# A change to a kernel

A Trainium2 kernel in Tile for eight cores. Each change is traced through the code before it is run; then its result is given, and at the end why.

## The reference

~~~python
import numpy as np
import jax
import jax.numpy as jnp
def _softmax(x, axis=-1):
    return jax.nn.softmax(x, axis=axis)
def _gelu(x):
    return jax.nn.gelu(x, approximate=True)
def _silu(x):
    return jax.nn.silu(x)
def _sigmoid(x):
    return jax.nn.sigmoid(x)
def _layernorm(x, axis=-1, eps=1e-05):
    m = jnp.mean(x, axis=axis, keepdims=True)
    v = jnp.var(x, axis=axis, keepdims=True)
    return (x - m) / jnp.sqrt(v + eps)
def _scatter_add(tgt, idx, src, axis=0):
    return tgt.at[idx].add(src)
def _segment_sum(src, seg, n):
    return jax.ops.segment_sum(src, seg, n)
kernel_name = 'mk_xattn_ffn_d1_seqx_r8_90b915'
def setup_float32(seed: int=0):
    np.random.seed(seed)
    _w = jnp.asarray
    def _rec_inputs():
        import jax
        import jax.numpy as jnp
        _rk = jax.random.key(0)
        x = 7.22e-05 + 1 * jax.random.normal(jax.random.fold_in(_rk, 1), (2, 512, 128), jnp.float32)
        _lenS = 512 - jax.random.randint(jax.random.fold_in(_rk, 7), (2,), 0, max(1, 512 // 4) + 1, jnp.int32)
        _lenS2 = 77 - jax.random.randint(jax.random.fold_in(_rk, 8), (2,), 0, max(1, 77 // 4) + 1, jnp.int32)
        _ctx_1024P = jax.random.normal(jax.random.fold_in(_rk, 11), (2, 16, 128), jnp.float32)
        _ctx_1024c = jax.random.dirichlet(jax.random.fold_in(_rk, 511), 0.3 * jnp.ones((16,), jnp.float32), (2, 77))
        _ctx_1024t = jnp.einsum('bsk,bkd->bsd', _ctx_1024c, _ctx_1024P)
        _ctx_1024t = _ctx_1024t * jax.lax.rsqrt(jnp.mean(jnp.square(_ctx_1024t)) + 1e-12) * 0.953939
        ctx_1024 = 4.13588e-05 + 0.999923 * (_ctx_1024t + 0.3 * jax.random.normal(jax.random.fold_in(_rk, 611), (2, 77, 128), jnp.float32))
        return (x, ctx_1024)
    x, ctx_1024 = _rec_inputs()
    def _L0_xattn_setup():
        import jax, jax.numpy as jnp
        import numpy as np
        EMBED_DIM = 128
        NUM_HEADS = 16
        HEAD_DIM = EMBED_DIM // NUM_HEADS
        key = jax.random.key(0)
        ks = jax.random.split(key, 12)
        B, S, D = (4, 256, EMBED_DIM)
        scale = 1.0 / np.sqrt(D)
        inp = {'query': jax.random.normal(ks[0], (B, S, D), jnp.float32), 'key': jax.random.normal(ks[1], (B, S, D), jnp.float32), 'value': jax.random.normal(ks[2], (B, S, D), jnp.float32), 'Wq': jax.random.normal(ks[3], (D, D), jnp.float32) * scale, 'bq': jnp.zeros((D,), jnp.float32), 'Wk': jax.random.normal(ks[4], (D, D), jnp.float32) * scale, 'bk': jnp.zeros((D,), jnp.float32), 'Wv': jax.random.normal(ks[5], (D, D), jnp.float32) * scale, 'bv': jnp.zeros((D,), jnp.float32), 'Wo': jax.random.normal(ks[6], (D, D), jnp.float32) * scale, 'bo': jnp.zeros((D,), jnp.float32)}
        return inp
    _L0_xattn_all = _L0_xattn_setup()
    _L0_xattn_in = {k: v for k, v in _L0_xattn_all.items() if k in ('Wq', 'bq', 'Wk', 'bk', 'Wv', 'bv', 'Wo', 'bo')}
    del _L0_xattn_all
    def _L0_ffn_setup():
        import jax, jax.numpy as jnp
        import numpy as np
        B, S, D = (4, 256, 128)
        E, F = (8, 512)
        key = jax.random.key(0)
        ks = jax.random.split(key, 5)
        x = jax.random.normal(ks[0], (B, S, D), dtype=jnp.float32)
        switch_w = jax.random.normal(ks[1], (D, E), dtype=jnp.float32) * D ** (-0.5)
        switch_b = jnp.zeros((E,), dtype=jnp.float32)
        w1 = jax.random.normal(ks[2], (E, D, F), dtype=jnp.float32) * D ** (-0.5)
        b1 = jnp.zeros((E, F), dtype=jnp.float32)
        w2 = jax.random.normal(ks[3], (E, F, D), dtype=jnp.float32) * F ** (-0.5)
        b2 = jnp.zeros((E, D), dtype=jnp.float32)
        return {'x': x, 'switch_w': switch_w, 'switch_b': switch_b, 'w1': w1, 'b1': b1, 'w2': w2, 'b2': b2}
    _L0_ffn_all = _L0_ffn_setup()
    _L0_ffn_in = {k: v for k, v in _L0_ffn_all.items() if k in ('switch_w', 'switch_b', 'w1', 'b1', 'w2', 'b2')}
    del _L0_ffn_all
    return {'x': x, 'ctx_1024': ctx_1024, 'L0_xattn_Wq': _L0_xattn_in['Wq'], 'L0_xattn_bq': _L0_xattn_in['bq'], 'L0_xattn_Wk': _L0_xattn_in['Wk'], 'L0_xattn_bk': _L0_xattn_in['bk'], 'L0_xattn_Wv': _L0_xattn_in['Wv'], 'L0_xattn_bv': _L0_xattn_in['bv'], 'L0_xattn_Wo': _L0_xattn_in['Wo'], 'L0_xattn_bo': _L0_xattn_in['bo'], 'L0_ffn_switch_w': _L0_ffn_in['switch_w'], 'L0_ffn_switch_b': _L0_ffn_in['switch_b'], 'L0_ffn_w1': _L0_ffn_in['w1'], 'L0_ffn_b1': _L0_ffn_in['b1'], 'L0_ffn_w2': _L0_ffn_in['w2'], 'L0_ffn_b2': _L0_ffn_in['b2']}
def reference_float32(x, ctx_1024, L0_xattn_Wq, L0_xattn_bq, L0_xattn_Wk, L0_xattn_bk, L0_xattn_Wv, L0_xattn_bv, L0_xattn_Wo, L0_xattn_bo, L0_ffn_switch_w, L0_ffn_switch_b, L0_ffn_w1, L0_ffn_b1, L0_ffn_w2, L0_ffn_b2):
    import jax
    import jax.numpy as jnp
    def _L0_xattn_ref(query, key, value, Wq, bq, Wk, bk, Wv, bv, Wo, bo):
        import jax, jax.numpy as jnp
        import numpy as np
        EMBED_DIM = 128
        NUM_HEADS = 16
        HEAD_DIM = EMBED_DIM // NUM_HEADS
        B, Sq, D = query.shape
        Sk = key.shape[1]
        H, Dh = (NUM_HEADS, HEAD_DIM)
        def proj(x, W, b):
            y = jnp.einsum('bsd,ed->bse', x, W) + b
            return y.reshape(x.shape[0], x.shape[1], H, Dh).transpose(0, 2, 1, 3)
        q = proj(query, Wq, bq)
        k = proj(key, Wk, bk)
        v = proj(value, Wv, bv)
        scores = jnp.einsum('bhqd,bhkd->bhqk', q, k) / jnp.sqrt(jnp.float32(Dh)).astype(q.dtype)
        attn = jax.nn.sigmoid(scores)
        out = jnp.einsum('bhqk,bhkd->bhqd', attn, v)
        out = out.transpose(0, 2, 1, 3).reshape(B, Sq, D)
        return jnp.einsum('bsd,ed->bse', out, Wo) + bo
    def _L0_ffn_ref(x, switch_w, switch_b, w1, b1, w2, b2):
        import jax, jax.numpy as jnp
        import numpy as np
        B, S, D = (4, 256, 128)
        E, F = (8, 512)
        b, s, d = x.shape
        t = x.reshape(-1, d)
        logits = t @ switch_w + switch_b
        route_prob = jax.nn.softmax(logits, axis=-1)
        route_prob_max = jnp.max(route_prob, axis=-1)
        routes = jnp.argmax(route_prob, axis=-1)
        out = jnp.zeros_like(t)
        n_experts = w1.shape[0]
        for e in range(n_experts):
            h = jax.nn.gelu(t @ w1[e] + b1[e])
            y = h @ w2[e] + b2[e]
            mask = (routes == e)[:, None]
            out = jnp.where(mask, y, out)
        out = out * route_prob_max[:, None]
        return out.reshape(b, s, d)
    x = x + _L0_xattn_ref(_layernorm(x, axis=-1), ctx_1024, ctx_1024, L0_xattn_Wq, L0_xattn_bq, L0_xattn_Wk, L0_xattn_bk, L0_xattn_Wv, L0_xattn_bv, L0_xattn_Wo, L0_xattn_bo)
    x = x + _L0_ffn_ref(_layernorm(x, axis=-1), L0_ffn_switch_w, L0_ffn_switch_b, L0_ffn_w1, L0_ffn_b1, L0_ffn_w2, L0_ffn_b2)
    return x
_drawn_inputs = setup_float32
def setup_float32(seed=0):
    import zlib
    import numpy as np
    out = dict(_drawn_inputs(seed))
    spreads = {'L0_xattn_bq': (0.0, 0.275),
     'L0_xattn_bk': (0.0, 0.1),
     'L0_xattn_bv': (0.0, 0.1),
     'L0_xattn_bo': (0.0, 0.8),
     'L0_ffn_switch_b': (0.0, 0.8),
     'L0_ffn_b1': (0.0, 0.8),
     'L0_ffn_b2': (0.0, 2.0)}
    factors = {'L0_ffn_switch_w': 4.611, 'L0_ffn_w1': 4.791, 'L0_ffn_w2': 4.31}
    for name, (base, spread) in spreads.items():
        noise = np.random.default_rng([zlib.crc32(name.encode()), seed]).standard_normal(out[name].shape)
        drawn = base * np.exp(spread * noise) if base else spread * noise
        out[name] = jnp.asarray(drawn.astype(out[name].dtype))
    for name, factor in factors.items():
        out[name] = (out[name] * factor).astype(out[name].dtype)
    return out
def setup_inputs():
    return {k: jnp.asarray(v).astype(jnp.bfloat16) for k, v in setup_float32(0).items()}
def reference(**inputs):
    out = reference_float32(**{k: v.astype(jnp.float32) for k, v in inputs.items()})
    return jax.tree.map(lambda v: v.astype(jnp.bfloat16), out)
~~~

## The kernel

This version passes the check below.

~~~python
import functools
import numpy as np
from concourse import mybir
import concourse.bass as bass
from concourse.kernels.custom_comms.operand import DstId, remote_transfer
from concourse.libnrt import (
    TRN2_NUM_CORES_PER_NODE,
    PhysicalAddress,
    get_dma_mask_from_physical,
    logical_to_physical_core_id,
)
BF = mybir.dt.bfloat16
FH = mybir.dt.float16
FP = mybir.dt.float32
U32 = mybir.dt.uint32
OP = mybir.AluOpType
ACT = mybir.ActivationFunctionType
ENG = mybir.EngineType
T = 128
D = 128
H = 16
SK = 77
KP = 80
HK = H * KP
NCH = HK // 128
E = 8
F = 512
NC4 = F // 128
XC = 138
C_EPS, C_LG, C_MN = 128, 129, 137
EPS = 1e-5
NODE = TRN2_NUM_CORES_PER_NODE
def input_shard_spec():
    return {
        "x": ("core_a", ("core_b", "hbm"), None),
        "ctx_1024": ("core_a", None, None),
    }
@functools.cache
def plan(node_id_4):
    phys = [
        logical_to_physical_core_id(lg, node_id_4, trn_type="TRN2") for lg in range(NODE)
    ]
    prog = {}
    for lg, ps in enumerate(phys):
        pd = phys[lg - lg % 8]
        prog[ps] = (lg % 8, pd, get_dma_mask_from_physical(ps, pd))
    return tuple(prog[p] for p in range(NODE))
def kernel(tc, ins, outs):
    nc = tc.nc
    with (
        tc.sbuf_pool(name="sb", bufs=1) as sb,
        tc.tile_pool(name="ps", bufs=1, space=bass.MemoryType.PSUM) as ps,
    ):
        every = sb.tile([T, 7, D], BF, name="every")
        with tc.manual_schedule(
            engines={ENG.PE, ENG.Activation, ENG.DVE, ENG.Pool, ENG.SP}
        ):
            res = body(tc, nc, sb, ps, ins, every)
        gather(tc, nc, sb, res, every, outs[0])
def gather(tc, nc, sb, res, every, out):
    same = plan(0) == plan(1)
    rows = lambda b, r0, n: out[b, r0 * T:(r0 + n) * T, :].rearrange(
        "(r p) d -> p r d", p=T
    )
    nc.sync.dma_start(out=rows(0, 0, 1), in_=res[:].unsqueeze(1))
    with tc.collective(
        replica_groups=[list(range(8))], shared_outs=[every[:]], sems=1
    ) as cc:
        for arm in tc.SwitchCoreId([ENG.Pool], n=NODE if same else 4 * NODE):
            rank, dst, mask = plan(arm.node_id_4 & 1)[arm.pa.phys]
            pa = PhysicalAddress.from_phys(dst)
            if rank:
                cc.remote_dma_fused([
                    remote_transfer(
                        dst_ids=[DstId(rid=pa.rid, pnc=pa.pnc)],
                        dma_engine_mask=mask,
                        remote_sem=cc.sems[0].sem,
                        src=res[:],
                        dst=every[:, rank - 1, :],
                    )
                ])
            else:
                cc.wait_entry_barrier(synchronizes=[every[:]])
                total = 0
                for m in plan(arm.node_id_4 & 1):
                    if m[1] == arm.pa.phys and m[0]:
                        total += bin(m[2]).count("1")
                cc.wait_inc(cc.sems[0], total, acquire=[every[:]])
    nc.sync.dma_start(out=rows(0, 1, 3), in_=every[:, 0:3, :])
    nc.scalar.dma_start(out=rows(1, 0, 4), in_=every[:, 3:7, :])
def body(tc, nc, sb, ps, ins, every):
    V, S, G, PE, SP = nc.vector, nc.scalar, nc.gpsimd, nc.tensor, nc.sync
    def pst(shape, tag, bufs, name):
        return ps.tile(shape, FP, tag=tag, bufs=bufs, name=name)
    def tr(name):
        return pst([128, 128], "tr", 2, "p_" + name)
    def tl(name, shape, dt=FH):
        return sb.tile(shape, dt, name=name)
    x = tl("x", [T, D], BF)
    ctx = tl("ctx", [SK, D], BF)
    wq = tl("wq", [D, D], BF)
    wk = tl("wk", [D, D], BF)
    wv = tl("wv", [D, D], BF)
    wo = tl("wo", [D, D], BF)
    bq = tl("bq", [D, 1], BF)
    bk = tl("bk", [D, 1], BF)
    bv = tl("bv", [D, 1], BF)
    bo = tl("bo", [D, 1], BF)
    sw = tl("sw", [D, E], BF)
    sbb = tl("sbb", [T, E], BF)
    b1p = tl("b1p", [128, F], BF)
    b2p = tl("b2p", [128, D], BF)
    w1 = [tl(f"w1_{i}", [D, 2, F], BF) for i in range(4)]
    w2 = [tl(f"w2_{i}", [128, 2, NC4, D], BF) for i in range(4)]
    col = lambda n: ins[n][:].rearrange("(p o) -> p o", o=1)
    SP.dma_start(out=x[:], in_=ins["x"][0])
    SP.dma_start(out=ctx[:], in_=ins["ctx_1024"][0])
    SP.dma_start(out=wk[:], in_=ins["L0_xattn_Wk"][:, :])
    SP.dma_start(out=wq[:], in_=ins["L0_xattn_Wq"][:, :])
    SP.dma_start(out=wv[:], in_=ins["L0_xattn_Wv"][:, :])
    SP.dma_start(out=sw[:], in_=ins["L0_ffn_switch_w"][:, :])
    SP.dma_start(out=wo[:], in_=ins["L0_xattn_Wo"][:, :])
    for i in range(4):
        SP.dma_start(
            out=w1[i][:],
            in_=ins["L0_ffn_w1"][2 * i:2 * i + 2].rearrange("e d f -> d e f"),
        )
        SP.dma_start(
            out=w2[i][:],
            in_=ins["L0_ffn_w2"][2 * i:2 * i + 2].rearrange(
                "e (p c) d -> p e c d", c=NC4
            ),
        )
    dum = tl("dum", [128, 1], FP)
    ones = tl("ones", [128, 128])
    ident = tl("ident", [128, 128])
    hm = tl("hm", [128, H])
    rhsE = tl("rhsE", [128, XC])
    mask = tl("mask", [128, H, KP])
    epc = tl("epc", [128, 2])
    nhalf = tl("nhalf", [128, 1], FP)
    ei = tl("ei", [128, E], FP)
    kT = tl("kT", [D, KP])
    vT = tl("vT", [D, KP])
    wrp = tl("wrp", [128, 128])
    epsv = float(np.sqrt(np.float64(128 * EPS)))
    eh = float(np.float16(epsv))
    el = float(np.float16(epsv - eh))
    V.memset(dum[:], 0.0)
    V.memset(hm[:], 1.0)
    V.memset(ones[:], 1.0)
    V.memset(epc[:, 0:1], eh)
    V.memset(epc[:, 1:2], el)
    V.memset(nhalf[:], -0.5)
    V.memset(rhsE[:, C_EPS:C_EPS + 1], 0.0)
    V.memset(rhsE[:, C_MN:C_MN + 1], 1.0 / 128)
    V.memset(kT[:], 0.0)
    V.memset(vT[:], 0.0)
    V.memset(b1p[:], 0.0)
    V.memset(b2p[:], 0.0)
    V.memset(wrp[:], 0.0)
    S.activation(dum[:], dum[:], ACT.Sigmoid)
    G.affine_select(
        out=hm[:], in_=hm[:], pattern=[[-8, H]], compare_op=OP.is_ge,
        fill=0.0, base=0, channel_multiplier=1,
    )
    G.affine_select(
        out=hm[:], in_=hm[:], pattern=[[8, H]], compare_op=OP.is_ge,
        fill=0.0, base=7, channel_multiplier=-1,
    )
    G.affine_select(
        out=ident[:], in_=ones[:], pattern=[[-1, 128]], compare_op=OP.is_equal,
        fill=0.0, base=0, channel_multiplier=1,
    )
    G.dma_start(out=bk[:], in_=col("L0_xattn_bk"))
    G.dma_start(out=bq[:], in_=col("L0_xattn_bq"))
    G.dma_start(out=bv[:], in_=col("L0_xattn_bv"))
    hh = H // 2
    V.tensor_scalar(rhsE[:, 0:D], ident[:], -1.0 / 128, None, OP.add)
    V.tensor_copy(mask[:, 0:hh, :], hm[:, 0:hh].unsqueeze(2).broadcast_to([128, hh, KP]))
    S.copy(mask[:, hh:, :], hm[:, hh:].unsqueeze(2).broadcast_to([128, hh, KP]))
    p_x, p_c = tr("x"), tr("ctx")
    PE.matmul(p_x[:], lhsT=x[:], rhs=ident[:], start=True, stop=True)
    PE.matmul(p_c[:, :SK], lhsT=ctx[:], rhs=ident[:SK, :SK], start=True, stop=True)
    st = tl("st", [T, 6], FP)
    V.bn_stats(st[:], x[:])
    xT = tl("xT", [D, T], BF)
    S.copy(xT[:], p_x[:])
    mv = tl("mv", [T, 2], FP)
    V.bn_aggr(mv[:], st[:])
    ve = tl("ve", [T, 1], FP)
    V.tensor_scalar(ve[:], mv[:, 1:2], EPS, None, OP.add)
    ctxT = tl("ctxT", [D, SK], BF)
    V.tensor_copy(ctxT[:], p_c[:, :SK])
    rs1 = tl("rs1", [T, 1], FP)
    G.tensor_tensor(rs1[:], ve[:], nhalf[:], OP.pow)
    p_xc = tr("xc")
    PE.matmul(p_xc[:], lhsT=rhsE[:, 0:D], rhs=xT[:], start=True, stop=True)
    p_wk = tr("wk")
    PE.matmul(p_wk[:], lhsT=wk[:], rhs=ident[:], start=True, stop=True)
    xcT = tl("xcT", [D, T])
    V.tensor_copy(xcT[:], p_xc[:])
    wkT = tl("wkT", [D, D], BF)
    S.copy(wkT[:], p_wk[:])
    p_wq = tr("wq")
    PE.matmul(p_wq[:], lhsT=wq[:], rhs=ident[:], start=True, stop=True)
    p_k = tr("kT")
    PE.matmul(p_k[:, :SK], lhsT=wkT[:], rhs=ctxT[:], start=True, stop=True)
    wqT = tl("wqT", [D, D], BF)
    S.copy(wqT[:], p_wq[:])
    V.tensor_scalar(kT[:, :SK], p_k[:, :SK], bk[:], None, OP.add)
    dg1 = tl("dg1", [T, T])
    V.tensor_scalar(dg1[:], ident[:], rs1[:], None, OP.mult)
    kTm = tl("kTm", [D, H, KP])
    for eng, h0, h1 in ((V, 0, 8), (G, 8, 16)):
        eng.tensor_tensor(
            kTm[:, h0:h1, :], kT[:].unsqueeze(1).broadcast_to([D, h1 - h0, KP]),
            mask[:, h0:h1, :], OP.mult,
        )
    G.dma_start(out=bo[:], in_=col("L0_xattn_bo"))
    G.affine_select(
        out=epc[:], in_=epc[:], pattern=[[0, 2]], compare_op=OP.is_equal,
        fill=0.0, base=0, channel_multiplier=1,
    )
    G.dma_start(
        out=sbb[:],
        in_=ins["L0_ffn_switch_b"][:].rearrange("(o e) -> o e", o=1).broadcast_to([T, E]),
    )
    G.dma_start(out=b1p[0:E, :], in_=ins["L0_ffn_b1"][:, :])
    G.dma_start(out=b2p[0:E, :], in_=ins["L0_ffn_b2"][:, :])
    G.iota(ei[:], pattern=[[1, E]], base=0, channel_multiplier=0,
           allow_small_or_imprecise_dtypes=True)
    G.memset(every[:], 0.0)
    p_wv = tr("wv")
    PE.matmul(p_wv[:], lhsT=wv[:], rhs=ident[:], start=True, stop=True)
    p_qt = tr("qt")
    PE.matmul(p_qt[:], lhsT=xcT[:], rhs=wqT[:], start=True, stop=True)
    wvT = tl("wvT", [D, D], BF)
    S.copy(wvT[:], p_wv[:])
    qt = tl("qt", [T, D])
    S.copy(qt[:], p_qt[:])
    p_v = tr("vT")
    PE.matmul(p_v[:, :SK], lhsT=wvT[:], rhs=ctxT[:], start=True, stop=True)
    p_q = tr("q")
    PE.matmul(p_q[:], lhsT=qt[:], rhs=dg1[:], start=True, stop=True)
    qT = tl("qT", [D, T])
    S.activation(qT[:], p_q[:], ACT.Identity, bias=bq[:])
    V.tensor_scalar(vT[:, :SK], p_v[:, :SK], bv[:], None, OP.add)
    p_cs = tr("csw")
    PE.matmul(p_cs[:, :E], lhsT=rhsE[:, 0:D], rhs=sw[:], start=True, stop=True)
    V.tensor_copy(rhsE[:, C_LG:C_LG + E], p_cs[:, :E])
    cswl = tl("cswl", [D, E])
    V.tensor_tensor(cswl[:], p_cs[:, :E], rhsE[:, C_LG:C_LG + E], OP.subtract)
    lg = slice(C_LG, C_LG + E)
    kflat = kTm[:].rearrange("p h k -> p (h k)")
    vTm = tl("vTm", [D, H, KP])
    vflat = vTm[:].rearrange("p h k -> p (h k)")
    at = tl("at", [128, NCH, T])
    SG = ((0, 4), (4, 4), (8, 2))
    sc = {}
    def scores(g):
        g0, gn = SG[g]
        sc[g] = pst([128, 512], "big", 5, f"sc{g}")
        for j in range(gn):
            c = g0 + j
            PE.matmul(
                sc[g][:, j * T:(j + 1) * T], lhsT=kflat[:, c * 128:(c + 1) * 128],
                rhs=qT[:], start=True, stop=True,
            )
        S.activation(
            at[:, g0:g0 + gn, :].rearrange("p c t -> p (c t)"), sc[g][:, :gn * T],
            ACT.Sigmoid, scale=float(1.0 / np.sqrt(8.0)),
        )
    bob = tl("bob", [D, T], BF)
    for h0, h1 in ((0, 8), (8, 16)):
        V.tensor_tensor(
            vTm[:, h0:h1, :], vT[:].unsqueeze(1).broadcast_to([D, h1 - h0, KP]),
            mask[:, h0:h1, :], OP.mult,
        )
    p_wo = pst([128, XC], "tr", 2, "p_woE")
    PE.matmul(p_wo[:], lhsT=wo[:], rhs=rhsE[:], start=True, stop=False)
    PE.matmul(p_wo[:, lg], lhsT=wo[:], rhs=cswl[:], start=False, stop=True)
    woE = tl("woE", [D, XC])
    S.copy(woE[:], p_wo[:])
    scores(0)
    scores(1)
    woL = tl("woL", [D, E])
    V.tensor_tensor(woL[:], p_wo[:, lg], woE[:, lg], OP.subtract)
    V.tensor_copy(bob[:], bo[:].broadcast_to([D, T]))
    x1 = pst([T, XC], "x1", 1, "x1")
    vo = tl("vo", [128, NCH, XC])
    VG = ((0, 3), (3, 3), (6, 3), (9, 1))
    def values(gi):
        g0, gn = VG[gi]
        p = pst([128, 3, XC], "big", 5, f"p_vo{g0}")
        for j in range(gn):
            c = g0 + j
            vch = vflat[:, c * 128:(c + 1) * 128]
            PE.matmul(p[:, j, :], lhsT=vch, rhs=woE[:], start=True, stop=False)
            PE.matmul(p[:, j, lg], lhsT=vch, rhs=woL[:], start=False, stop=True)
        V.tensor_copy(vo[:, g0:g0 + gn, :], p[:, :gn, :])
    def mix(c, stop=False):
        PE.matmul(x1[:], lhsT=at[:, c, :], rhs=vo[:, c, :], start=False, stop=stop)
    values(0)
    scores(2)
    S.activation(dum[:], dum[:], ACT.Gelu_apprx_tanh)
    values(1)
    PE.matmul(x1[:], lhsT=xT[:], rhs=rhsE[:], start=True, stop=False)
    PE.matmul(x1[:, lg], lhsT=xT[:], rhs=cswl[:], start=False, stop=False)
    for i in range(2):
        PE.matmul(x1[:, C_EPS:C_EPS + 1], lhsT=ones[:], rhs=epc[:, i:i + 1],
                  start=False, stop=False)
    values(2)
    values(3)
    PE.matmul(x1[:], lhsT=bob[:], rhs=rhsE[:], start=False, stop=False)
    PE.matmul(x1[:, lg], lhsT=bob[:], rhs=cswl[:], start=False, stop=False)
    for c in range(NCH):
        mix(c, c == NCH - 1)
    zt = {}
    def zbias(e):
        z = pst([128, NC4, T], "big", 5, f"z{e}")
        for c in range(NC4):
            PE.matmul(z[:, c, :], lhsT=b1p[:, c::NC4],
                      rhs=ident[:, e:e + 1].broadcast_to([128, T]),
                      start=(c == 0), stop=False)
        zt[e] = z
    for e in range(5):
        zbias(e)
    junk = tl("junk", [T, D + 1], FP)
    v2 = tl("v2", [T, 1], FP)
    S.activation(junk[:], x1[:, 0:D + 1], ACT.Square,
                 scale=float(1.0 / np.sqrt(128.0)), accum_out=v2[:])
    rs2 = tl("rs2", [T, 1], FP)
    G.tensor_tensor(rs2[:], v2[:], nhalf[:], OP.pow)
    x1f = tl("x1f", [T, D], BF)
    V.tensor_copy(x1f[:], x1[:, 0:D])
    mean = tl("mean", [T, 1], FP)
    V.tensor_copy(mean[:], x1[:, C_MN:C_MN + 1])
    rawl = tl("rawl", [T, E], FP)
    V.tensor_copy(rawl[:], x1[:, lg])
    dg2 = tl("dg2", [T, T])
    V.tensor_scalar(dg2[:], ident[:], rs2[:], None, OP.mult)
    p_xn = tr("xn2")
    PE.matmul(p_xn[:], lhsT=x1f[:], rhs=dg2[:], start=True, stop=True)
    xn2T = tl("xn2T", [D, T], BF)
    S.copy(xn2T[:], p_xn[:])
    lgt = tl("lgt", [T, E], FP)
    V.scalar_tensor_tensor(lgt[:], rawl[:], rs2[:], sbb[:], OP.mult, OP.add)
    mx = tl("mx", [T, E], FP)
    V.max(mx[:], lgt[:])
    dl = tl("dl", [T, E], FP)
    V.tensor_scalar(dl[:], lgt[:], mx[:, 0:1], None, OP.subtract)
    ix = tl("ix", [T, E], U32)
    V.max_index(ix[:], mx[:], lgt[:])
    ixf = tl("ixf", [T, 1], FP)
    V.tensor_copy(ixf[:], ix[:, 0:1])
    acc0 = tl("acc0", [T, D], FP)
    V.tensor_scalar(acc0[:], x1[:, 0:D], mean[:], None, OP.add)
    ht = {}
    def up(e):
        z = zt[e]
        for c in range(NC4):
            PE.matmul(z[:, c, :], lhsT=w1[e // 2][:, e % 2, c::NC4],
                      rhs=xn2T[:], start=False, stop=(c == NC4 - 1))
        h = sb.tile([128, NC4, T], BF, tag="h", bufs=3, name=f"h{e}")
        S.activation(h[:], z[:], ACT.Gelu_apprx_tanh)
        ht[e] = h
    acc = [acc0]
    res = tl("res", [T, D], BF)
    def down(e):
        y = tr(f"y{e}")
        for c in range(NC4):
            PE.matmul(y[:], lhsT=ht[e][:, c, :], rhs=w2[e // 2][:, e % 2, c, :],
                      start=(c == 0), stop=(c == NC4 - 1))
        nxt = res if e == E - 1 else sb.tile([T, D], FP, tag="acc", bufs=3,
                                             name=f"acc{e + 1}")
        V.scalar_tensor_tensor(nxt[:], y[:], wr[:, e:e + 1], acc[0][:], OP.mult, OP.add)
        acc[0] = nxt
    up(0)
    th = tl("th", [T, E], FP)
    S.activation(th[:], dl[:], ACT.Tanh, scale=0.5)
    den = tl("den", [T, E], FP)
    V.tensor_scalar(den[:], th[:], -1.0, 1.0, OP.mult, OP.add)
    V.reciprocal(den[:], den[:])
    ex = tl("ex", [T, E], FP)
    sm = tl("sm", [T, 1], FP)
    V.scalar_tensor_tensor(ex[:], th[:], 1.0, den[:], OP.add, OP.mult, accum_out=sm[:])
    pr = tl("pr", [T, 1], FP)
    V.reciprocal(pr[:], sm[:])
    wr = tl("wr", [T, E], FP)
    V.tensor_scalar(wr[:], ei[:], ixf[:], pr[:], OP.is_equal, OP.mult)
    V.tensor_copy(wrp[:, 0:E], wr[:])
    for e in range(1, 5):
        up(e)
    down(0)
    zbias(5)
    up(5)
    down(1)
    zbias(6)
    up(6)
    p_wr = pst([128, 128], "x1", 1, "p_wrT")
    PE.matmul(p_wr[:], lhsT=wrp[:], rhs=ident[:], start=True, stop=True)
    wrT = tl("wrT", [128, T])
    V.tensor_copy(wrT[:], p_wr[:])
    zbias(7)
    up(7)
    down(2)
    p_bb = pst([128, 128], "x1", 1, "p_bb")
    PE.matmul(p_bb[:], lhsT=wrT[:], rhs=b2p[:], start=True, stop=True)
    accb = tl("accb", [T, D], FP)
    V.tensor_tensor(accb[:], p_bb[:], acc[0][:], OP.add)
    acc[0] = accb
    for e in range(3, E):
        down(e)
    return res
~~~

## The check

Each version is built for the chip and then run in the instruction-level simulator with its race detector on. The run must end, and the outputs must be finite and agree with the reference within bounds. A version can fail by a data race, a semaphore race, a deadlock, NaN or inf, wrong values, a read of memory that it has not written, or a refusal by the build. The simulator fills memory that was never written with NaN and refuses most reads of bytes that still belong to an earlier tile. Tile gives a tile its slot at its first write; tiles of one tag take their slots in the order in which the code first writes them, while other ready work may be reordered; a deadlock over slots is found when the kernel is built.

## Change 1, to the kernel above

~~~diff
--- before.py
+++ after.py
@@ -113,6 +113,14 @@
     w1 = [tl(f"w1_{i}", [D, 2, F], BF) for i in range(4)]
     w2 = [tl(f"w2_{i}", [128, 2, NC4, D], BF) for i in range(4)]
     col = lambda n: ins[n][:].rearrange("(p o) -> p o", o=1)
+    dum = tl("dum", [128, 1], FP)
+    ones = tl("ones", [128, 128])
+    hm = tl("hm", [128, H])
+    V.memset(dum[:], 0.0)
+    V.memset(hm[:], 1.0)
+    V.memset(ones[:], 1.0)
+    V.memset(b1p[:], 0.0)
+    V.memset(b2p[:], 0.0)
     SP.dma_start(out=x[:], in_=ins["x"][0])
     SP.dma_start(out=ctx[:], in_=ins["ctx_1024"][0])
     SP.dma_start(out=wk[:], in_=ins["L0_xattn_Wk"][:, :])
@@ -120,6 +128,13 @@
     SP.dma_start(out=wv[:], in_=ins["L0_xattn_Wv"][:, :])
     SP.dma_start(out=sw[:], in_=ins["L0_ffn_switch_w"][:, :])
     SP.dma_start(out=wo[:], in_=ins["L0_xattn_Wo"][:, :])
+    SP.dma_start(out=bo[:], in_=col("L0_xattn_bo"))
+    SP.dma_start(out=b1p[0:E, :], in_=ins["L0_ffn_b1"][:, :])
+    SP.dma_start(
+        out=sbb[:],
+        in_=ins["L0_ffn_switch_b"][:].rearrange("(o e) -> o e", o=1).broadcast_to([T, E]),
+    )
+    SP.dma_start(out=b2p[0:E, :], in_=ins["L0_ffn_b2"][:, :])
     for i in range(4):
         SP.dma_start(
             out=w1[i][:],
@@ -131,10 +146,7 @@
                 "e (p c) d -> p e c d", c=NC4
             ),
         )
-    dum = tl("dum", [128, 1], FP)
-    ones = tl("ones", [128, 128])
     ident = tl("ident", [128, 128])
-    hm = tl("hm", [128, H])
     rhsE = tl("rhsE", [128, XC])
     mask = tl("mask", [128, H, KP])
     epc = tl("epc", [128, 2])
@@ -146,9 +158,6 @@
     epsv = float(np.sqrt(np.float64(128 * EPS)))
     eh = float(np.float16(epsv))
     el = float(np.float16(epsv - eh))
-    V.memset(dum[:], 0.0)
-    V.memset(hm[:], 1.0)
-    V.memset(ones[:], 1.0)
     V.memset(epc[:, 0:1], eh)
     V.memset(epc[:, 1:2], el)
     V.memset(nhalf[:], -0.5)
@@ -156,8 +165,6 @@
     V.memset(rhsE[:, C_MN:C_MN + 1], 1.0 / 128)
     V.memset(kT[:], 0.0)
     V.memset(vT[:], 0.0)
-    V.memset(b1p[:], 0.0)
-    V.memset(b2p[:], 0.0)
     V.memset(wrp[:], 0.0)
     S.activation(dum[:], dum[:], ACT.Sigmoid)
     G.affine_select(
@@ -196,15 +203,15 @@
     G.tensor_tensor(rs1[:], ve[:], nhalf[:], OP.pow)
     p_xc = tr("xc")
     PE.matmul(p_xc[:], lhsT=rhsE[:, 0:D], rhs=xT[:], start=True, stop=True)
-    p_wk = tr("wk")
+    p_wk = pst([128, 512], "big", 5, "p_wk")[:, :128]
     PE.matmul(p_wk[:], lhsT=wk[:], rhs=ident[:], start=True, stop=True)
     xcT = tl("xcT", [D, T])
     V.tensor_copy(xcT[:], p_xc[:])
     wkT = tl("wkT", [D, D], BF)
     S.copy(wkT[:], p_wk[:])
-    p_wq = tr("wq")
+    p_wq = pst([128, 512], "big", 5, "p_wq")[:, :128]
     PE.matmul(p_wq[:], lhsT=wq[:], rhs=ident[:], start=True, stop=True)
-    p_k = tr("kT")
+    p_k = pst([128, 512], "big", 5, "p_kT")[:, :128]
     PE.matmul(p_k[:, :SK], lhsT=wkT[:], rhs=ctxT[:], start=True, stop=True)
     wqT = tl("wqT", [D, D], BF)
     S.copy(wqT[:], p_wq[:])
@@ -212,28 +219,21 @@
     dg1 = tl("dg1", [T, T])
     V.tensor_scalar(dg1[:], ident[:], rs1[:], None, OP.mult)
     kTm = tl("kTm", [D, H, KP])
-    for eng, h0, h1 in ((V, 0, 8), (G, 8, 16)):
+    for eng, h0, h1 in ((V, 0, 10), (G, 10, 16)):
         eng.tensor_tensor(
             kTm[:, h0:h1, :], kT[:].unsqueeze(1).broadcast_to([D, h1 - h0, KP]),
             mask[:, h0:h1, :], OP.mult,
         )
-    G.dma_start(out=bo[:], in_=col("L0_xattn_bo"))
     G.affine_select(
         out=epc[:], in_=epc[:], pattern=[[0, 2]], compare_op=OP.is_equal,
         fill=0.0, base=0, channel_multiplier=1,
     )
-    G.dma_start(
-        out=sbb[:],
-        in_=ins["L0_ffn_switch_b"][:].rearrange("(o e) -> o e", o=1).broadcast_to([T, E]),
-    )
-    G.dma_start(out=b1p[0:E, :], in_=ins["L0_ffn_b1"][:, :])
-    G.dma_start(out=b2p[0:E, :], in_=ins["L0_ffn_b2"][:, :])
     G.iota(ei[:], pattern=[[1, E]], base=0, channel_multiplier=0,
            allow_small_or_imprecise_dtypes=True)
     G.memset(every[:], 0.0)
-    p_wv = tr("wv")
+    p_wv = pst([128, 512], "big", 5, "p_wv")[:, :128]
     PE.matmul(p_wv[:], lhsT=wv[:], rhs=ident[:], start=True, stop=True)
-    p_qt = tr("qt")
+    p_qt = pst([128, 512], "big", 5, "p_qt")[:, :128]
     PE.matmul(p_qt[:], lhsT=xcT[:], rhs=wqT[:], start=True, stop=True)
     wvT = tl("wvT", [D, D], BF)
     S.copy(wvT[:], p_wv[:])
@@ -272,22 +272,29 @@
             ACT.Sigmoid, scale=float(1.0 / np.sqrt(8.0)),
         )
     bob = tl("bob", [D, T], BF)
-    for h0, h1 in ((0, 8), (8, 16)):
+    def vexp(h0, h1):
         V.tensor_tensor(
             vTm[:, h0:h1, :], vT[:].unsqueeze(1).broadcast_to([D, h1 - h0, KP]),
             mask[:, h0:h1, :], OP.mult,
         )
+    vexp(0, 6)
     p_wo = pst([128, XC], "tr", 2, "p_woE")
     PE.matmul(p_wo[:], lhsT=wo[:], rhs=rhsE[:], start=True, stop=False)
     PE.matmul(p_wo[:, lg], lhsT=wo[:], rhs=cswl[:], start=False, stop=True)
     woE = tl("woE", [D, XC])
     S.copy(woE[:], p_wo[:])
-    scores(0)
-    scores(1)
+    x1 = pst([T, XC], "x1", 1, "x1")
+    PE.matmul(x1[:], lhsT=xT[:], rhs=rhsE[:], start=True, stop=False)
+    PE.matmul(x1[:, lg], lhsT=xT[:], rhs=cswl[:], start=False, stop=False)
+    for i in range(2):
+        PE.matmul(x1[:, C_EPS:C_EPS + 1], lhsT=ones[:], rhs=epc[:, i:i + 1],
+                  start=False, stop=False)
+    V.tensor_copy(bob[:], bo[:].broadcast_to([D, T]))
+    PE.matmul(x1[:], lhsT=bob[:], rhs=rhsE[:], start=False, stop=False)
+    PE.matmul(x1[:, lg], lhsT=bob[:], rhs=cswl[:], start=False, stop=False)
     woL = tl("woL", [D, E])
     V.tensor_tensor(woL[:], p_wo[:, lg], woE[:, lg], OP.subtract)
-    V.tensor_copy(bob[:], bo[:].broadcast_to([D, T]))
-    x1 = pst([T, XC], "x1", 1, "x1")
+    vexp(6, 16)
     vo = tl("vo", [128, NCH, XC])
     VG = ((0, 3), (3, 3), (6, 3), (9, 1))
     def values(gi):
@@ -301,19 +308,14 @@
         V.tensor_copy(vo[:, g0:g0 + gn, :], p[:, :gn, :])
     def mix(c, stop=False):
         PE.matmul(x1[:], lhsT=at[:, c, :], rhs=vo[:, c, :], start=False, stop=stop)
+    scores(0)
     values(0)
+    scores(1)
+    values(1)
     scores(2)
     S.activation(dum[:], dum[:], ACT.Gelu_apprx_tanh)
-    values(1)
-    PE.matmul(x1[:], lhsT=xT[:], rhs=rhsE[:], start=True, stop=False)
-    PE.matmul(x1[:, lg], lhsT=xT[:], rhs=cswl[:], start=False, stop=False)
-    for i in range(2):
-        PE.matmul(x1[:, C_EPS:C_EPS + 1], lhsT=ones[:], rhs=epc[:, i:i + 1],
-                  start=False, stop=False)
     values(2)
     values(3)
-    PE.matmul(x1[:], lhsT=bob[:], rhs=rhsE[:], start=False, stop=False)
-    PE.matmul(x1[:, lg], lhsT=bob[:], rhs=cswl[:], start=False, stop=False)
     for c in range(NCH):
         mix(c, c == NCH - 1)
     zt = {}
@@ -324,7 +326,7 @@
                       rhs=ident[:, e:e + 1].broadcast_to([128, T]),
                       start=(c == 0), stop=False)
         zt[e] = z
-    for e in range(5):
+    for e in range(3):
         zbias(e)
     junk = tl("junk", [T, D + 1], FP)
     v2 = tl("v2", [T, 1], FP)
@@ -342,6 +344,7 @@
     V.tensor_scalar(dg2[:], ident[:], rs2[:], None, OP.mult)
     p_xn = tr("xn2")
     PE.matmul(p_xn[:], lhsT=x1f[:], rhs=dg2[:], start=True, stop=True)
+    zbias(3)
     xn2T = tl("xn2T", [D, T], BF)
     S.copy(xn2T[:], p_xn[:])
     lgt = tl("lgt", [T, E], FP)
@@ -362,20 +365,29 @@
         for c in range(NC4):
             PE.matmul(z[:, c, :], lhsT=w1[e // 2][:, e % 2, c::NC4],
                       rhs=xn2T[:], start=False, stop=(c == NC4 - 1))
-        h = sb.tile([128, NC4, T], BF, tag="h", bufs=3, name=f"h{e}")
+        h = sb.tile([128, NC4, T], BF, tag="h", bufs=8, name=f"h{e}")
         S.activation(h[:], z[:], ACT.Gelu_apprx_tanh)
         ht[e] = h
-    acc = [acc0]
+    acc = [acc0, None]
     res = tl("res", [T, D], BF)
     def down(e):
         y = tr(f"y{e}")
         for c in range(NC4):
             PE.matmul(y[:], lhsT=ht[e][:, c, :], rhs=w2[e // 2][:, e % 2, c, :],
                       start=(c == 0), stop=(c == NC4 - 1))
-        nxt = res if e == E - 1 else sb.tile([T, D], FP, tag="acc", bufs=3,
-                                             name=f"acc{e + 1}")
-        V.scalar_tensor_tensor(nxt[:], y[:], wr[:, e:e + 1], acc[0][:], OP.mult, OP.add)
-        acc[0] = nxt
+        i = e % 2
+        if e == E - 1:
+            nxt = res
+            src = sb.tile([T, D], FP, name="both")
+            V.tensor_tensor(src[:], acc[0][:], acc[1][:], OP.add)
+        else:
+            nxt = sb.tile([T, D], FP, name=f"acc{e + 1}")
+            src = acc[i]
+        if src is None:
+            V.tensor_scalar(nxt[:], y[:], wr[:, e:e + 1], None, OP.mult)
+        else:
+            V.scalar_tensor_tensor(nxt[:], y[:], wr[:, e:e + 1], src[:], OP.mult, OP.add)
+        acc[i] = nxt
     up(0)
     th = tl("th", [T, E], FP)
     S.activation(th[:], dl[:], ACT.Tanh, scale=0.5)
@@ -390,6 +402,7 @@
     wr = tl("wr", [T, E], FP)
     V.tensor_scalar(wr[:], ei[:], ixf[:], pr[:], OP.is_equal, OP.mult)
     V.tensor_copy(wrp[:, 0:E], wr[:])
+    zbias(4)
     for e in range(1, 5):
         up(e)
     down(0)
@@ -408,8 +421,8 @@
     p_bb = pst([128, 128], "x1", 1, "p_bb")
     PE.matmul(p_bb[:], lhsT=wrT[:], rhs=b2p[:], start=True, stop=True)
     accb = tl("accb", [T, D], FP)
-    V.tensor_tensor(accb[:], p_bb[:], acc[0][:], OP.add)
-    acc[0] = accb
+    V.tensor_tensor(accb[:], p_bb[:], acc[1][:], OP.add)
+    acc[1] = accb
     for e in range(3, E):
         down(e)
     return res
~~~

### Trace

1. The hunks, in order.
 - `dum`, `ones`, `hm` and the memsets of `dum`, `hm`, `ones`, `b1p`, `b2p` move above the SP loads; their old lines go.
 - The loads of `bo`, `b1p`, `sbb`, `b2p` move from the G queue to SP, ahead of `w1`/`w2`.
 - `p_wk`, `p_wq`, `p_kT`, `p_wv`, `p_qt` move from tag `tr` (2 banks) to `big` (5 banks), sliced `[:, :128]`.
 - The `kTm` split goes from 8/8 to 10/6 heads.
 - `vTm` is built by `vexp(0, 6)` and later `vexp(6, 16)`.
 - The opening matmuls of `x1` and the `bob` matmuls move ahead of the scores; scores and values interleave.
 - `zbias(3)` goes after `p_xn`, and `zbias(4)` just before `up(1)`.
 - `h` gets 8 slots; `acc` becomes two chains joined in `both`; the bias sum joins `acc[1]`.

2. Early names and memsets. `tl`, `V` and `b1p` are all defined above the new block, and `ones`, `hm`, `dum` are first read later by `S.activation` and `affine_select`. `rhsE`, `kT`, `vT`, `wrp`, `epc` and `nhalf` keep their tiles and memsets. No name is read before it is bound.

3. Moved loads. Could `SP.dma_start(out=b1p[0:E, :], ...)` land before `V.memset(b1p[:], 0.0)`? The memset comes earlier in the code, so Tile records a write after write and SP waits on V. V's first five memsets wait on nothing, so SP cannot be stuck. The same holds for `b2p`.
 On legality, the dtypes agree (BF to BF), there is no accumulate or transpose, and the Trainium skill's DMA page restricts only cast and accumulate to GpSimd. The zero-step source of `sbb` is a repeated source, which that page permits. `bo` is 128 two-byte elements and `sbb` 128 short rows, far from 65,535 descriptors per engine. The readers are `bob`, `lgt`, `zbias` and `p_bb`, all after these lines.

4. Slots of `tr`. First writes are now p_x, p_ctx, p_xc, p_vT, p_q, p_csw, p_woE, p_xn2, y0, y1 and so on, with two slots.
 - p_xc needs p_x, released by `S.copy(xT[:], p_x[:])`, which precedes it.
 - p_vT needs p_ctx, released by the `ctxT` copy. p_q needs p_xc, released by `xcT`.
 - p_csw needs p_vT, released by the `vT` add. p_woE needs p_q, released by the `qT` activation.
 - p_xn2 needs p_csw, released by the `cswl` subtract. y0 needs p_woE, whose last reader is the `woL` subtract, earlier in V's order.
 - y1 needs p_xn2, released by `S.copy(xn2T[:], p_xn[:])`; later y tiles follow their `down` lines.
 Each release stands before the write that needs it.

5. Slots of `big`. Numbering first writes: 0 p_wk, 1 p_wq, 2 p_kT, 3 p_wv, 4 p_qt, 5 sc0, 6 p_vo0, 7 sc1, 8 p_vo3, 9 sc2, 10 p_vo6, 11 p_vo9, 12 to 16 z0 to z4, 17 z5. Tile n needs tile n−5 gone if the slots rotate.
 sc0 needs the `wkT` copy; p_vo0 the `wqT` copy; sc1 the `kT` add; p_vo3 the `wvT` copy; sc2 the `qt` copy. p_vo6 needs sc0's Sigmoid, and p_vo9 p_vo0's `vo` copy. z0 needs sc1, z1 p_vo3, z2 sc2, z3 p_vo6, z4 p_vo9; z5 needs z0, freed by the Gelu in `up(0)`. All those readers precede. z5, z6 and z7 free up behind `up(0)`, `up(1)`, `up(2)`. Banks total 2 + 5 + 1 = 8, within PSUM.

6. The slice form. `pst(...)[:, :128]` yields an access pattern, then sliced again as `p_wk[:]` or `p_k[:, :SK]`. The language describes such views and indexes them further (`x_tiled[i, :, :]`). Each reader touches only written columns: 128 for four of them, 77 for p_kT.

7. Engine cycles around the moved `x1`. PE now runs p_woE, then `x1` on `xT`/`rhsE`/`cswl`, then `ones`/`epc`, then `bob`.
 Does PE wait for something behind PE? `epc` comes from a G `affine_select` behind G's `kTm` part, which needs only `kT` and `mask`. `bob` is a V copy behind `vexp(0, 6)`, which needs `vT` from p_vT, an earlier PE write. V's `woL` needs p_wo and S's `woE`, both earlier. V then does `vexp(6, 16)` before any `vo` copy, and PE's `values(0)` needs `woL` and `vTm`, which V issues without waiting on PE after p_wo. No cycle forms.

8. Accumulation bits. `x1` is the only tile of tag `x1` until p_wrT, so no other `start=True` hits its bank between its opening matmul and `mix`. By the Trainium skill's PSUM page a `first_mm` clears the bits of its own bank, so score and value groups in other banks leave `x1` alone. Every remaining `x1` matmul has `start=False` and falls on columns already written by the 138-column first one. The terms are the same as before: xT, cswl, epc twice, bob, cswl, ten mixes.
 In `zbias`, c = 0 clears the bank and c = 1 to 3 overwrite cleared bits; `up` then adds. z3 and z4 are each filled before `up(3)`, `up(4)`.

9. Head ranges. `kTm` writes 0..10 and 10..16, a full cover; `vTm` 0..6 and 6..16, a full cover. `values(0)` reads flat columns 0..383, heads 0 to 4, written by the first part; `values(1)` reads 384..767, heads 4 to 9, after both parts in code order. V and G write disjoint parts of `kTm`. No uncovered byte remains.

10. The accumulator chains. `acc = [acc0, None]`.
 - down(0): acc1 = y0·w0 + acc0. down(1): source None, acc2 = y1·w1. down(2): acc3 = y2·w2 + acc1.
 - accb = p_bb + acc2 and becomes `acc[1]`. down(3): acc4 on accb. down(4): acc5 on acc3. down(5): acc6 on acc4. down(6): acc7 on acc5.
 - down(7): `both` = acc7 + acc6, and res = y7·w7 + both.
 All eight experts, acc0 and the bias enter once. Every operand is legal: one PSUM input, the rest SBUF starting at partition 0.

11. Tags of the new tiles. `nxt = sb.tile([T, D], FP, name=f"acc{e + 1}")` has no tag in a pool with `bufs=1`. If all shared the tag `nxt`, acc2 would wait for acc1, whose reader is down(2): a deadlock. The names differ, and `tl` gives dozens of live tiles distinct slots through `name=` alone, while `h` needed an explicit `tag="h"` to share. So the name serves as the tag and acc1 to acc7 stand apart.
 Growth is 5 more KiB of `h` and a few of 512 bytes; the large tiles (w1 and w2 at 8 KiB each for all four, others under 3 KiB) leave SBUF far from full.

12. Weighing. The riskiest new accesses are the untagged `acc` tiles and the early `x1` group. Distinct `name=` values settle the first, and the sole use of bank `x1` until `p_wr` settles the second. Slots, waits and arithmetic all close, so the forecast is that the version passes.

Verdict before the run: it passes the check (chance of passing: 90 in 100).

### Result

The version passed the check.

## Why change 1 passed

A near version gave wrong values:

~~~text
AssertionError: relative error 1.074499e-01 > 2e-2
assert 0.10744992707315414 < 0.02
~~~

From that version to this one:

~~~diff
--- before.py
+++ after.py
@@ -114,4 +114,12 @@
     w2 = [tl(f"w2_{i}", [128, 2, NC4, D], BF) for i in range(4)]
     col = lambda n: ins[n][:].rearrange("(p o) -> p o", o=1)
+    dum = tl("dum", [128, 1], FP)
+    ones = tl("ones", [128, 128])
+    hm = tl("hm", [128, H])
+    V.memset(dum[:], 0.0)
+    V.memset(hm[:], 1.0)
+    V.memset(ones[:], 1.0)
+    V.memset(b1p[:], 0.0)
+    V.memset(b2p[:], 0.0)
     SP.dma_start(out=x[:], in_=ins["x"][0])
     SP.dma_start(out=ctx[:], in_=ins["ctx_1024"][0])
@@ -139,8 +147,5 @@
             ),
         )
-    dum = tl("dum", [128, 1], FP)
-    ones = tl("ones", [128, 128])
     ident = tl("ident", [128, 128])
-    hm = tl("hm", [128, H])
     rhsE = tl("rhsE", [128, XC])
     mask = tl("mask", [128, H, KP])
@@ -154,7 +159,4 @@
     eh = float(np.float16(epsv))
     el = float(np.float16(epsv - eh))
-    V.memset(dum[:], 0.0)
-    V.memset(hm[:], 1.0)
-    V.memset(ones[:], 1.0)
     V.memset(epc[:, 0:1], eh)
     V.memset(epc[:, 1:2], el)
@@ -164,6 +166,4 @@
     V.memset(kT[:], 0.0)
     V.memset(vT[:], 0.0)
-    V.memset(b1p[:], 0.0)
-    V.memset(b2p[:], 0.0)
     V.memset(wrp[:], 0.0)
     S.activation(dum[:], dum[:], ACT.Sigmoid)
~~~

The place most easily broken is the order between the zeroing and the loading of the two padded bias tiles. `V.memset(b1p[:], 0.0)` writes all 128 partitions, and `SP.dma_start(out=b1p[0:E, :], ...)` then writes partitions 0 to 7; `b2p` is handled alike. Tile orders overlapping writes in the order of the code, by the language rule that it tracks write-after-write dependencies. The value kept is therefore that of the later line.

The change moves these loads from late on the G queue to SP ahead of `w1`. It moves `V.memset(b1p[:], 0.0)` and `V.memset(b2p[:], 0.0)` above them too.

The near version differs only in those memset and tile lines: its memsets stand after the loads. There the zeros are the later write, so `b1` and `b2` vanish from `zbias` and `p_bb`. Nothing races and nothing is unwritten, hence a finite error: `relative error 1.074499e-01 > 2e-2`. The biases are not small, since the setup draws them with spreads 0.8 and 2.0. The message does not name the tiles; the diff leaves only these, because the `dum`, `hm` and `ones` memsets precede their first readers in both versions.

In the kernel before the change the loads stood on G after the memsets in the code, which protected them.

On a chip. No chip run of this version is shown, and a pass in the simulator leaves that open.

The trace in hindsight. The forecast was right. Step 3 decided it: it found the memset earlier in the code than the load, so the load is the later write. It weighed an ordering race, though, while the near version shows the real risk was the reverse order, zeros over data.

Step 12 ranks the `acc` tiles and the early `x1` group as riskiest and leaves out the pair that in fact broke; that is a ranking, not a false count.

The pass settles, for the builder and simulator, the doubts over untagged tiles named apart (step 11), the sliced `pst` views (step 6) and the `big` slots (step 5). Step 11 rested in part on a guess that a name serves as a tag.

To carry over. When a load into a zero-padded tile is moved earlier, check that the tile's memset still stands before it in the code: Tile will order the two writes faithfully either way, and the wrong order erases the data without a race.
